# Start-up reordering of the first input tile: engine assignment and the edge-column waits before its moves

A Trainium2 kernel in raw Bass, reviewed for correctness before it was run.

## The reference

~~~python
import numpy as np
import jax
import jax.numpy as jnp
def _softmax(x, axis=-1):
    return jax.nn.softmax(x, axis=axis)
def _gelu(x):
    return jax.nn.gelu(x, approximate=True)
def _silu(x):
    return jax.nn.silu(x)
def _sigmoid(x):
    return jax.nn.sigmoid(x)
def _layernorm(x, axis=-1, eps=1e-05):
    m = jnp.mean(x, axis=axis, keepdims=True)
    v = jnp.var(x, axis=axis, keepdims=True)
    return (x - m) / jnp.sqrt(v + eps)
def _scatter_add(tgt, idx, src, axis=0):
    return tgt.at[idx].add(src)
def _segment_sum(src, seg, n):
    return jax.ops.segment_sum(src, seg, n)
kernel_name = 'mk_adaln_ffn_d1_seqx_r4_00b0e8'
def setup_inputs(seed: int=0):
    np.random.seed(seed)
    _w = jnp.asarray
    def _rec_inputs():
        import jax
        import jax.numpy as jnp
        _rk = jax.random.key(seed)
        x = -0.000125 + 0.9999 * jax.random.normal(jax.random.fold_in(_rk, 1), (32, 64, 1024), jnp.float32)
        _lenS = 64 - jax.random.randint(jax.random.fold_in(_rk, 7), (32,), 0, max(1, 64 // 4) + 1, jnp.int32)
        _lenS2 = 64 - jax.random.randint(jax.random.fold_in(_rk, 8), (32,), 0, max(1, 64 // 4) + 1, jnp.int32)
        cond_128 = 0.0061147 + 1.02565 * jax.random.normal(jax.random.fold_in(_rk, 11), (32, 128), jnp.float32)
        fside_S_0 = -0.022604 + 0.987366 * jax.random.normal(jax.random.fold_in(_rk, 12), (64,), jnp.float32)
        return (x, cond_128, fside_S_0)
    x, cond_128, fside_S_0 = _rec_inputs()
    def _L0_cond_setup():
        import jax, jax.numpy as jnp
        import numpy as np
        from jax import lax
        N, C_IN, L = (32, 64, 1024)
        C_OUT, K, GROUPS = (64, 9, 4)
        C_DIM, PAD, STRIDE = (128, 4, 1)
        key = jax.random.key(seed)
        k1, k2, k3, k4, k5 = jax.random.split(key, 5)
        x = jax.random.normal(k1, (N, C_IN, L), dtype=jnp.float32)
        c = jax.random.normal(k2, (N, C_DIM), dtype=jnp.float32)
        weight = jax.random.normal(k3, (C_OUT, C_IN // GROUPS, K), dtype=jnp.float32)
        c_weight = jax.random.normal(k4, (C_OUT, C_DIM), dtype=jnp.float32)
        bias = jax.random.normal(k5, (C_OUT,), dtype=jnp.float32)
        return {'x': x, 'c': c, 'weight': weight, 'c_weight': c_weight, 'bias': bias}
    _L0_cond_all = _L0_cond_setup()
    _L0_cond_in = {k: v for k, v in _L0_cond_all.items() if k in ('weight', 'c_weight')}
    del _L0_cond_all
    def _L0_ffn_setup():
        import jax, jax.numpy as jnp
        import numpy as np
        SCALE = 16.0 / 8.0
        key = jax.random.key(seed)
        ks = jax.random.split(key, 6)
        B, S, IN, OUT, E, R = (4, 512, 1024, 1024, 4, 8)
        x = jax.random.normal(ks[0], (B, S, IN), dtype=jnp.float32)
        W = jax.random.normal(ks[1], (OUT, IN), dtype=jnp.float32) * 0.02
        b = jax.random.normal(ks[2], (OUT,), dtype=jnp.float32) * 0.02
        A = jax.random.normal(ks[3], (E, R, IN), dtype=jnp.float32) * 0.02
        Bm = jax.random.normal(ks[4], (E, OUT, R), dtype=jnp.float32) * 0.02
        Wr = jax.random.normal(ks[5], (E, IN), dtype=jnp.float32) * 0.02
        return {'x': x, 'W': W, 'b': b, 'A': A, 'Bm': Bm, 'Wr': Wr}
    _L0_ffn_all = _L0_ffn_setup()
    _L0_ffn_in = {k: v for k, v in _L0_ffn_all.items() if k in ('W', 'b', 'A', 'Bm', 'Wr')}
    del _L0_ffn_all
    return {'x': x, 'cond_128': cond_128, 'fside_S_0': fside_S_0, 'L0_cond_weight': _L0_cond_in['weight'], 'L0_cond_c_weight': _L0_cond_in['c_weight'], 'L0_ffn_W': _L0_ffn_in['W'], 'L0_ffn_b': _L0_ffn_in['b'], 'L0_ffn_A': _L0_ffn_in['A'], 'L0_ffn_Bm': _L0_ffn_in['Bm'], 'L0_ffn_Wr': _L0_ffn_in['Wr']}
def reference(x, cond_128, fside_S_0, L0_cond_weight, L0_cond_c_weight, L0_ffn_W, L0_ffn_b, L0_ffn_A, L0_ffn_Bm, L0_ffn_Wr):
    import jax
    import jax.numpy as jnp
    def _L0_cond_ref(x, c, weight, c_weight, bias):
        import jax, jax.numpy as jnp
        import numpy as np
        from jax import lax
        N, C_IN, L = (32, 64, 1024)
        C_OUT, K, GROUPS = (64, 9, 4)
        C_DIM, PAD, STRIDE = (128, 4, 1)
        out = lax.conv_general_dilated(x, weight, window_strides=(STRIDE,), padding=[(PAD, PAD)], dimension_numbers=('NCH', 'OIH', 'NCH'), feature_group_count=GROUPS)
        ctx = jnp.einsum('nd,od->no', c, c_weight)
        out = out + ctx[:, :, None] + bias[None, :, None]
        return out
    def _L0_ffn_ref(x, W, b, A, Bm, Wr):
        import jax, jax.numpy as jnp
        import numpy as np
        SCALE = 16.0 / 8.0
        base_out = jnp.einsum('bsi,oi->bso', x, W) + b
        gates = jax.nn.softmax(jnp.einsum('bsi,ei->bse', x, Wr), axis=-1)
        proj_r = jnp.einsum('bsi,eri->bser', x, A)
        lora_out = jnp.einsum('bser,eor->bseo', proj_r, Bm)
        lora_mix = jnp.einsum('bse,bseo->bso', gates * SCALE, lora_out)
        return base_out + lora_mix
    x = x + _L0_ffn_ref(_L0_cond_ref(x, cond_128, L0_cond_weight, L0_cond_c_weight, fside_S_0), L0_ffn_W, L0_ffn_b, L0_ffn_A, L0_ffn_Bm, L0_ffn_Wr)
    return x
_drawn_inputs = setup_inputs
def setup_inputs(seed=0):
    import zlib
    import numpy as np
    out = dict(_drawn_inputs(seed))
    spreads = {}
    factors = {'L0_ffn_b': 30.598}
    for name, (base, spread) in spreads.items():
        noise = np.random.default_rng([zlib.crc32(name.encode()), seed]).standard_normal(out[name].shape)
        drawn = base * np.exp(spread * noise) if base else spread * noise
        out[name] = jnp.asarray(drawn.astype(out[name].dtype))
    for name, factor in factors.items():
        out[name] = (out[name] * factor).astype(out[name].dtype)
    return out
~~~

## The kernel before

This version passed the check below.

~~~python
from contextlib import ExitStack
import concourse.bass as bass
from concourse import mybir
F32 = mybir.dt.float32
F32R = mybir.dt.float32r
ALU = mybir.AluOpType
ACT = mybir.ActivationFunctionType
AX_X = mybir.AxisListType.X
P = 128
BANK = 512
Q = 32
UNROLL = 4
LORA_SCALE = 2.0
def adaln_ffn(nc, x, cond, bias, conv_w, c_weight, W, b, A, Bm, Wr, out):
    N, C, L = x.shape
    C_OUT, CI, K = conv_w.shape
    COND = cond.shape[1]
    M = W.shape[0]
    EXPERTS, RANK = A.shape[0], A.shape[1]
    G = C // CI
    O = C_OUT // G
    R = L // P
    HALF = R // 2
    PAIR = P // C
    TILES = N // PAIR
    ER = EXPERTS * RANK
    HEAD = EXPERTS + ER
    COLS = HEAD + M
    MT = M // P
    SPLIT = 354
    BOUNDS = [0, SPLIT, 2 * SPLIT, COLS]
    NB = len(BOUNDS) - 1
    W_NEED = [max(0, -(-(z - HEAD) // P)) for z in BOUNDS]
    GN = PAIR * G
    RB = BANK // P
    assert C == C_OUT and K == 2 * HALF + 1 and R * CI == P and R * O == P and PAIR == 2
    assert G * P == BANK and R == 2 * RB and COLS - 2 * SPLIT <= BANK
    AHEAD = 3
    TAIL = TILES - AHEAD
    JB = P // Q
    GB = G // 2
    R2 = Q // O
    W_BUFS = MT // 2
    DIAG = BANK // C_OUT
    assert (TAIL - 1) % UNROLL == 0 and R2 * JB == R
    G_HI, G_HI2, G_LO, ONES = 0, ER, 2 * ER, 3 * ER
    x_rows = x.rearrange("n c l -> (n c) l")
    out_rows = out.rearrange("n c l -> (n c) l")
    with ExitStack() as ctx:
        def sb(name, shape, dt=F32):
            return ctx.enter_context(nc.sbuf_tensor(name, shape, dt))
        def sem(name):
            return ctx.enter_context(nc.semaphore(name))
        x_sb = sb("x_sb", [P, UNROLL, L])
        y_sb = sb("y_sb", [P, 2, M])
        xr = sb("xr", [P, R, P + 1])
        xp = sb("xp", [P, PAIR, G, P + 1])
        xp_hi = sb("xp_hi", [P, PAIR, G, P + 1], F32R)
        xp_lo = sb("xp_lo", [P, PAIR, G, P + 1], F32R)
        ht = sb("ht", [P, JB, 2, PAIR * GB, Q])
        hq = sb("hq", [P, JB, 2 * PAIR * GB * Q])
        h32 = sb("h32", [P, R, P])
        h_hi = sb("h_hi", [P, 2, R, P], F32R)
        h_lo = sb("h_lo", [P, 2, R, P], F32R)
        w_hi = sb("w_hi", [P, R, COLS], F32R)
        w_lo = sb("w_lo", [P, R, COLS], F32R)
        w_nat = sb("w_nat", [P, W_BUFS, L])
        head_nat = sb("head_nat", [HEAD, L])
        toep_hi = sb("toep_hi", [P, 2, G, R, O], F32R)
        toep_lo = sb("toep_lo", [P, 2, G, R, O], F32R)
        band = sb("band", [C_OUT, R, 2, CI, R])
        conv_nat = sb("conv_nat", [C_OUT, CI * K])
        cond_nat = sb("cond_nat", [N, COND])
        cw_nat = sb("cw_nat", [C_OUT, COND])
        cond_t = sb("cond_t", [COND, N + C_OUT])
        bias_sb = sb("bias_sb", [N, C_OUT])
        shift = sb("shift", [N, C_OUT])
        shift_hi = sb("shift_hi", [N, C_OUT], F32R)
        shift_lo = sb("shift_lo", [N, C_OUT], F32R)
        diag_hi = sb("diag_hi", [N, DIAG, C_OUT], F32R)
        diag_lo = sb("diag_lo", [N, DIAG, C_OUT], F32R)
        shift_all = sb("shift_all", [P, N * C_OUT])
        ident = sb("ident", [P, P])
        ones = sb("ones", [N, P], F32R)
        bm_nat = sb("bm_nat", [P, MT, EXPERTS, RANK])
        b_nat = sb("b_nat", [P, MT])
        up_nat = sb("up_nat", [P, MT, P])
        up = sb("up", [P, M], F32R)
        gate = sb("gate", [P, 8])
        gates = sb("gates", [P, EXPERTS])
        mixed = sb("mixed", [P, ER])
        mix_parts = sb("mix_parts", [P, P])
        mix_t = sb("mix_t", [P, P], F32R)
        ps = ctx.enter_context(nc.psum_tensor("ps", [P, 8, BANK], F32))
        PREP = 2 * NB
        x_loaded = [sem(f"x_loaded{i}") for i in range(UNROLL)]
        y_free = [sem(f"y_free{i}") for i in range(2)]
        w_loaded = [sem(f"w_loaded{i}") for i in range(MT)]
        conv_loaded = sem("conv_loaded")
        cond_loaded = sem("cond_loaded")
        head_loaded = sem("head_loaded")
        up_loaded = sem("up_loaded")
        ident_ready = sem("ident_ready")
        pool_step = sem("pool_step")
        band_ready = sem("band_ready")
        edges_ready = sem("edges_ready")
        fill_step = sem("fill_step")
        up_parts = sem("up_parts")
        setup_done = sem("setup_done")
        act_took = sem("act_took")
        dve_took = sem("dve_took")
        w_hi_ready = sem("w_hi_ready")
        shift_step = sem("shift_step")
        diag_ready = sem("diag_ready")
        xr_ready = sem("xr_ready")
        xp_loaded = sem("xp_loaded")
        xp_rest_loaded = sem("xp_rest_loaded")
        xp_hi_ready = sem("xp_hi_ready")
        xp_lo_ready = sem("xp_lo_ready")
        conv_done = sem("conv_done")
        turned = sem("turned")
        hq_loaded = sem("hq_loaded")
        h_ready = sem("h_ready")
        h_hi_ready = sem("h_hi_ready")
        h_lo_ready = sem("h_lo_ready")
        head_done = sem("head_done")
        max_ready = sem("max_ready")
        exp_ready = sem("exp_ready")
        gate_step = sem("gate_step")
        mix_ready = sem("mix_ready")
        mix_turned = sem("mix_turned")
        mix_t_ready = sem("mix_t_ready")
        y_done = sem("y_done")
        y_ready = sem("y_ready")
        y_part_ready = sem("y_part_ready")
        GATE_STEPS = 5
        w = [[("w", (mt, half)) for half in range(2)] for mt in range(MT)]
        BEFORE_0 = w[0] + [("toep", 0), ("toep", 1)] + w[1] + [("cond", 0), ("ctx", 0), ("head", 0)] + w[2]
        BEFORE_1 = w[3] + w[4] + [("shift", 0)] + w[5]
        IN_P = w[6] + w[7] + [("shift", 1), ("up", 0), ("up", 1), ("shift", 2), ("shift", 3)]
        SETUP = BEFORE_0 + BEFORE_1 + IN_P
        BY_ACT = ("cond", "shift", "up")
        SPLIT_KINDS = ("w", "head", "toep")
        n_wide = len(BEFORE_0 + BEFORE_1)
        BANKS = [k % 6 if k < n_wide else NB + k % NB for k in range(len(SETUP))]
        def place(kind, index):
            return SETUP.index((kind, index))
        def setup_bank(k):
            return ps[:, BANKS[k], :]
        def taken(eng, k):
            mine = SETUP[k][0] in BY_ACT
            n = sum((kind in BY_ACT) == mine for kind, _ in SETUP[:k + 1])
            eng.wait_ge(act_took if mine else dve_took, n)
        def hi_count(k):
            return sum(kind in SPLIT_KINDS for kind, _ in SETUP[:k + 1])
        def loads(t, m):
            return (t - m) * (16 // UNROLL) + 16
        def frees(t, b):
            return (t - b) * 8 + 16
        block = ctx.enter_context(nc.Block())
        BY_SP = (5, 3)
        def move_x(eng, pairs=range(GN), sp_moves=True):
            for sg in pairs:
                eng.dma_start(xp[:, sg // G, sg % G, :], xr[sg * CI:(sg + 1) * CI, :, :]
                              ).then_inc(xp_loaded if sp_moves else xp_rest_loaded, 16)
        def x_moved(eng, t):
            if isinstance(t, int) and t < 2:
                eng.wait_ge(xp_loaded, 16 * sum(BY_SP[:t + 1]))
                eng.wait_ge(xp_rest_loaded, 16 * (GN * (t + 1) - sum(BY_SP[:t + 1])))
            else:
                eng.wait_ge(xp_loaded, 16 * (GN * (t - 1) + sum(BY_SP)))
        def move_h(eng):
            for q in range(JB):
                eng.dma_start(hq[:, q, :], ht[q * Q:(q + 1) * Q, :, :, :, :].rearrange("p j b c i -> p j (b c i)")
                              ).then_inc(hq_loaded, 16)
        def load_w(eng, mt):
            eng.dma_start(w_nat[:, mt % W_BUFS, :], W[mt * P:(mt + 1) * P, :]).then_inc(w_loaded[mt], 16)
        @block.sync
        def _(sp):
            def load_x(m, row):
                sp.dma_start(x_sb[:, m, :], x_rows[bass.ds(row, P), :]).then_inc(x_loaded[m], 16)
            def store(b, row):
                sp.dma_start(out_rows[bass.ds(row, P), :], y_sb[:, b, :]).then_inc(y_free[b], 16)
            load_x(0, 0)
            sp.dma_start(conv_nat[:], conv_w.rearrange("o c k -> o (c k)")).then_inc(conv_loaded, 16)
            sp.wait_ge(edges_ready, 5)
            sp.wait_ge(xr_ready, 1)
            move_x(sp, range(BY_SP[0]))
            load_x(1, P)
            sp.wait_ge(xr_ready, 2)
            sp.wait_ge(xp_lo_ready, 1)
            move_x(sp, range(BY_SP[1]))
            sp.wait_ge(turned, 2)
            move_h(sp)
            load_x(2, 2 * P)
            sp.wait_ge(xr_ready, 3)
            sp.wait_ge(xp_lo_ready, 2)
            move_x(sp)
            sp.wait_ge(turned, 4)
            sp.wait_ge(h_ready, 1)
            move_h(sp)
            def slot(t, m):
                if not isinstance(t, int) or t > 0:
                    sp.wait_ge(y_ready, t)
                    store((m + 1) % 2, (t - 1) * P)
                if not isinstance(t, int) or t + AHEAD < TILES:
                    load_x((m + AHEAD) % UNROLL, (t + AHEAD) * P)
                    sp.wait_ge(xr_ready, t + AHEAD + 1)
                    move_x(sp)
                if not isinstance(t, int) or t + 2 < TILES:
                    sp.wait_ge(turned, 2 * t + 6)
                    move_h(sp)
            slot(0, 0)
            with sp.Fori(0, (TAIL - 1) // UNROLL) as i:
                for k in range(UNROLL):
                    slot(i * UNROLL + (k + 1), (k + 1) % UNROLL)
            for t in range(TAIL, TILES):
                slot(t, t % UNROLL)
            for i in range(NB):
                a, z = max(BOUNDS[i], HEAD) - HEAD, BOUNDS[i + 1] - HEAD
                sp.wait_ge(y_part_ready, i + 1)
                sp.dma_start(out_rows[(TILES - 1) * P:TILES * P, a:z], y_sb[:, 1, a:z]).then_inc(y_free[1], 16)
            sp.wait_ge(y_free[0], 16 + 16 * TILES // 2)
            sp.wait_ge(y_free[1], 16 + 16 * (TILES // 2 - 1 + NB))
        @block.gpsimd
        def _(pool):
            nc.gpsimd.memset(ident[:], 0.0).then_inc(pool_step, 1)
            pool.wait_ge(pool_step, 1)
            nc.gpsimd.affine_select(out=ident[:], in_=ident[:], compare_op=ALU.not_equal, fill=1.0,
                                    base=0, pattern=[[-1, P]], channel_multiplier=1).then_inc(ident_ready, 1)
            pool.dma_start(cond_nat[:], cond).then_inc(cond_loaded, 16)
            pool.dma_start(cw_nat[:], c_weight).then_inc(cond_loaded, 16)
            pool.dma_start(bias_sb[:], bias.rearrange("(a o) -> a o", a=1).broadcast_to([N, C_OUT])).then_inc(cond_loaded, 16)
            pool.dma_start(head_nat[0:EXPERTS, :], Wr).then_inc(head_loaded, 16)
            pool.dma_start(head_nat[EXPERTS:HEAD, :], A.rearrange("e r l -> (e r) l")).then_inc(head_loaded, 16)
            pool.wait_ge(edges_ready, 5)
            pool.wait_ge(xr_ready, 1)
            move_x(pool, range(BY_SP[0], GN), sp_moves=False)
            x_moved(pool, 0)
            for mt in range(W_BUFS - 1, MT):
                if mt == MT - 2:
                    pool.wait_ge(hq_loaded, 16 * JB)
                if mt >= W_BUFS:
                    pool.wait_ge(setup_done, place("w", (mt - W_BUFS, 1)) + 1)
                load_w(pool, mt)
                if mt == MT - 3:
                    pool.wait_ge(xr_ready, 2)
                    pool.wait_ge(xp_lo_ready, 1)
                    move_x(pool, range(BY_SP[1], GN), sp_moves=False)
            for e in range(EXPERTS):
                pool.dma_start(bm_nat[:, :, e, :], Bm[e].rearrange("(m p) r -> p m r", p=P)).then_inc(up_loaded, 16)
            pool.dma_start(b_nat[:], b.rearrange("(m p) -> p m", p=P), allow_slow_non_contiguous=True).then_inc(up_loaded, 16)
        @block.tensor
        def _(pe):
            def turn(out_ap, in_ap):
                n = in_ap.shape[0]
                return pe.transpose(out_ap, in_ap, ident[0:n, 0:n])
            def convolve(b, n, unused):
                pe.wait_ge(xp_lo_ready, n)
                unused()
                out_b = ps[:, PREP + b, :].rearrange("p (s g j) -> p g s j", s=PAIR, g=GB)
                for gg in range(GB):
                    g = b * GB + gg
                    for i in range(2):
                        for lhs, rhs in ((toep_hi, xp_hi), (toep_lo, xp_hi), (toep_hi, xp_lo)):
                            last = pe.matmul(out_b[:, gg], lhs[:, i, g, :, :].rearrange("p r o -> p (r o)"),
                                             rhs[:, :, g, i:i + P],
                                             start=(i == 0 and lhs is toep_hi and rhs is xp_hi),
                                             stop=(i == 1 and rhs is xp_lo))
                last.then_inc(conv_done, 1)
            def product(buf, i, rs):
                a, z = BOUNDS[i], BOUNDS[i + 1]
                acc = ps[:, NB * buf + i, 0:z - a]
                for r in rs:
                    for lhs, rhs in ((h_hi, w_hi), (h_hi, w_lo), (h_lo, w_hi)):
                        last = pe.matmul(acc, lhs[:, buf, r, :], rhs[:, r, a:z],
                                         start=(r == 0 and lhs is h_hi and rhs is w_hi),
                                         stop=(r == R - 1 and lhs is h_lo))
                if rs[-1] == R - 1 and i == 0:
                    last.then_inc(head_done, 1)
            def lora_up(buf, banks):
                for i in banks:
                    a = max(BOUNDS[i], HEAD)
                    z = BOUNDS[i + 1]
                    pe.matmul(ps[:, NB * buf + i, a - BOUNDS[i]:z - BOUNDS[i]], mix_t[:], up[:, a - HEAD:z - HEAD],
                              start=False, stop=True, skip_group_check=True).then_inc(y_done, 1)
            def setup(k):
                kind, index = SETUP[k]
                bank = setup_bank(k)
                before = [n for n in range(k) if BANKS[n] == BANKS[k]]
                if before:
                    taken(pe, before[-1])
                if kind == "toep":
                    pe.wait_ge(band_ready, 2 * R)
                    for r in range(R):
                        last = turn(bank[:, r * C_OUT:(r + 1) * C_OUT],
                                    band[:, r, index, :, :].rearrange("p c l -> p (c l)"))
                elif kind == "cond":
                    pe.wait_ge(cond_loaded, 48)
                    turn(bank[:, 0:N], cond_nat[:])
                    last = turn(bank[:, N:N + C_OUT], cw_nat[:])
                elif kind == "ctx":
                    taken(pe, place("cond", 0))
                    last = pe.matmul(bank[0:N, 0:C_OUT], cond_t[:, 0:N], cond_t[:, N:N + C_OUT],
                                     start=True, stop=True)
                elif kind == "shift":
                    if index == 0:
                        pe.wait_ge(edges_ready, 4)
                    pe.wait_ge(diag_ready, 2 * index + 2)
                    for diag in (diag_hi, diag_lo):
                        last = pe.matmul(bank, ones[:], diag[:].rearrange("p n o -> p (n o)"),
                                         start=(diag is diag_hi), stop=(diag is diag_lo))
                elif kind == "head":
                    pe.wait_ge(head_loaded, 32)
                    src = head_nat[:].rearrange("p (j r) -> p r j", r=R)
                    for r in range(R):
                        last = turn(bank[:, r * HEAD:(r + 1) * HEAD], src[:, r, :])
                elif kind == "w":
                    mt, half = index
                    if half == 0:
                        pe.wait_ge(w_loaded[mt], 16)
                    src = w_nat[:, mt % W_BUFS, :].rearrange("p (j r) -> p r j", r=R)
                    for i in range(RB):
                        last = turn(bank[:, i * P:(i + 1) * P], src[:, half * RB + i, :])
                elif kind == "up":
                    if index == 0:
                        pe.wait_ge(up_parts, 5)
                    for i in range(MT // 2):
                        last = turn(bank[:, i * P:(i + 1) * P], up_nat[:, index * MT // 2 + i, :])
                last.then_inc(setup_done, 1)
            def keep_busy(count, lhs, rhs):
                for _ in range(count):
                    pe.matmul(ps[:, PREP + 1, 0:rhs.shape[1]], lhs, rhs, start=True, stop=True)
            pe.wait_ge(edges_ready, 4)
            keep_busy(22, ones[:], ones[:])
            pe.wait_ge(ident_ready, 1)
            for group in BEFORE_0:
                setup(place(*group))
            taken(pe, place("toep", 1))
            convolve(0, 1, lambda: None)
            convolve(1, 1, lambda: None)
            for group in BEFORE_1:
                setup(place(*group))
            pe.wait_ge(turned, 2)
            keep_busy(20, toep_hi[:, 0, 0, :, :].rearrange("p r o -> p (r o)"),
                      toep_hi[:, 0, :, :, :].rearrange("p g r o -> p (g r o)"))
            convolve(0, 2, lambda: None)
            convolve(1, 2, lambda: None)
            def tile(t, m):
                buf = m % 2
                first = isinstance(t, int) and t == 0
                ahead = not isinstance(t, int) or t + 2 < TILES
                at_setup = [(0, 2), (0, 4), (0, 6), (1, 0), (1, 1), (1, 4), (1, 5), (1, 7), (2, 3)]
                at_conv_0, at_conv_1, at_mix = ((1, 6), (2, 1), (2, 6)) if first else ((1, 2), (1, 5), (2, 3))
                at_up = (2, 7) if first else (2, 6)
                if isinstance(t, int) and t == TILES - 1:
                    at_mix, at_up = (2, 0), (2, 2)
                def bank_0_unused():
                    pe.wait_ge(turned, 2 * t + 3)
                    if not first:
                        pe.wait_ge(mix_t_ready, t)
                for i in range(NB):
                    if first:
                        taken(pe, place("w", (W_NEED[i + 1] - 1, 1)))
                    if first and i == 0:
                        taken(pe, place("shift", 0))
                        taken(pe, n_wide - 1)
                    if i == 0:
                        pe.wait_ge(h_lo_ready, t + 1)
                    for r in range(R):
                        product(buf, i, (r,))
                        if first and (i, r) in at_setup:
                            setup(place(*IN_P[at_setup.index((i, r))]))
                        if (i, r) == at_conv_0 and ahead:
                            convolve(0, t + 3, bank_0_unused)
                        if (i, r) == at_conv_1 and ahead:
                            convolve(1, t + 3, lambda: pe.wait_ge(turned, 2 * t + 4))
                        if (i, r) == at_mix:
                            if ahead:
                                pe.wait_ge(turned, 2 * t + 5)
                            pe.wait_ge(mix_ready, t + 1)
                            turn(ps[:, PREP, 0:P], mix_parts[:]).then_inc(mix_turned, 1)
                        if (i, r) == at_up:
                            if first:
                                taken(pe, place("up", 1))
                            pe.wait_ge(mix_t_ready, t + 1)
                            lora_up(buf, range(NB - 1))
                lora_up(buf, (NB - 1,))
            tile(0, 0)
            with pe.Fori(0, (TAIL - 1) // UNROLL) as i:
                for k in range(UNROLL):
                    tile(i * UNROLL + (k + 1), (k + 1) % UNROLL)
            for t in range(TAIL, TILES):
                tile(t, t % UNROLL)
        @block.scalar
        def _(act):
            for mt in range(W_BUFS - 1):
                load_w(act, mt)
            act.wait_ge(edges_ready, 1)
            nc.scalar.copy(gate[:, 0:1], gate[:, 1:2])
            def reorder_x(t, m):
                act.wait_ge(x_loaded[m], loads(t, m))
                src = x_sb[:, m, :].rearrange("p (b r) -> p r b", r=R)
                if isinstance(t, int) and t == 0:
                    nc.scalar.copy(xr[:, HALF:R, 0:P], src[:, 0:HALF, :]).then_inc(xr_ready, 1)
                else:
                    nc.scalar.copy(xr[:, 0:HALF, 1:P + 1], src[:, HALF:R, :])
                    nc.scalar.copy(xr[:, HALF:R, 0:P], src[:, 0:HALF, :]).then_inc(xr_ready, 1)
            def split_x(t):
                x_moved(act, t)
                if not isinstance(t, int) or t > 0:
                    act.wait_ge(conv_done, 2 * t)
                nc.scalar.copy(xp_hi[:], xp[:]).then_inc(xp_hi_ready, 1)
            def round_h(buf, t):
                act.wait_ge(h_ready, t + 1)
                nc.scalar.copy(h_hi[:, buf, :, :], h32[:]).then_inc(h_hi_ready, 1)
            def setup(k):
                kind, index = SETUP[k]
                bank = setup_bank(k)
                act.wait_ge(setup_done, k + 1)
                if kind == "toep":
                    nc.scalar.copy(toep_hi[:, index, :, :, :].rearrange("p g r o -> p r g o"),
                                   bank.rearrange("p (r g o) -> p r g o", r=R, g=G)).then_inc(w_hi_ready, 1)
                elif kind == "cond":
                    nc.scalar.copy(cond_t[:], bank[:, 0:N + C_OUT]).then_inc(act_took, 1)
                elif kind == "shift":
                    nc.scalar.copy(shift_all[:, index * BANK:(index + 1) * BANK], bank).then_inc(act_took, 1)
                elif kind == "head":
                    nc.scalar.copy(w_hi[:, :, 0:HEAD],
                                   bank[:, 0:R * HEAD].rearrange("p (r c) -> p r c", r=R)).then_inc(w_hi_ready, 1)
                elif kind == "w":
                    mt, half = index
                    a = HEAD + mt * P
                    nc.scalar.copy(w_hi[:, half * RB:(half + 1) * RB, a:a + P],
                                   bank.rearrange("p (r c) -> p r c", r=RB)).then_inc(w_hi_ready, 1)
                elif kind == "up":
                    nc.scalar.copy(up[:, index * BANK:(index + 1) * BANK], bank).then_inc(act_took, 1)
            def groups(names):
                for group in names:
                    if group[0] != "ctx":
                        setup(place(*group))
            reorder_x(0, 0)
            groups(BEFORE_0[:-4])
            split_x(0)
            groups(BEFORE_0[-4:])
            reorder_x(1, 1)
            groups(BEFORE_1)
            split_x(1)
            round_h(0, 0)
            reorder_x(2, 2)
            groups(IN_P[:5])
            split_x(2)
            groups(IN_P[5:-1])
            def tile(t, m):
                buf = m % 2
                if not isinstance(t, int) or 0 < t < TILES - 2:
                    split_x(t + 2)
                if not isinstance(t, int) or t + 1 < TILES:
                    round_h(1 - buf, t + 1)
                if not isinstance(t, int) or t + AHEAD < TILES:
                    reorder_x(t + AHEAD, (m + AHEAD) % UNROLL)
                if isinstance(t, int) and t == 0:
                    groups(IN_P[-1:])
                act.wait_ge(max_ready, t + 1)
                nc.scalar.activation(gate[:, 4:4 + EXPERTS], ps[:, NB * buf, 0:EXPERTS], ACT.Exp,
                                     bias=gate[:, 0:1], accum_out=gate[:, 1:2]).then_inc(exp_ready, 1)
                act.wait_ge(mix_turned, t + 1)
                nc.scalar.copy(mix_t[:], ps[:, PREP, 0:P]).then_inc(mix_t_ready, 1)
            tile(0, 0)
            with act.Fori(0, (TAIL - 1) // UNROLL) as i:
                for k in range(UNROLL):
                    tile(i * UNROLL + (k + 1), (k + 1) % UNROLL)
            for t in range(TAIL, TILES):
                tile(t, t % UNROLL)
        @block.vector
        def _(dve):
            def split_x(t):
                dve.wait_ge(xp_hi_ready, t + 1)
                nc.vector.tensor_tensor(xp_lo[:], xp[:], xp_hi[:].bitcast(F32), ALU.subtract).then_inc(xp_lo_ready, 1)
            def turn_conv(b, t):
                dve.wait_ge(conv_done, 2 * t + b + 1)
                nc.vector.transpose(ht[:, :, b, :, :].rearrange("p j c i -> p c j i"),
                                    ps[:, PREP + b, :].rearrange("p (c i j) -> p c j i", j=JB, i=Q)
                                    ).then_inc(turned, 1)
            def add_shift(t):
                if not isinstance(t, int) or t > 0:
                    dve.wait_ge(h_lo_ready, t)
                dve.wait_ge(hq_loaded, 16 * JB * (t + 1))
                width = PAIR * C_OUT
                add = shift_all[:, t * width:(t + 1) * width] if isinstance(t, int) else \
                    shift_all[:, bass.ds(t * width, width)]
                add = add.rearrange("p (q s b g o) -> p q b s g o", q=1, s=PAIR, b=2, g=GB)
                src = hq[:].rearrange("p q (b s g r o) -> p q b s g r o", b=2, s=PAIR, g=GB, r=R2)
                dst = h32[:].rearrange("p (q r) (s b g o) -> p q r b s g o", r=R2, s=PAIR, b=2, g=GB)
                for b in range(2):
                    for r in range(R2):
                        last = nc.vector.tensor_tensor(dst[:, :, r, b], src[:, :, b, :, :, r, :],
                                                       add[:, :, b].broadcast_to([P, JB, PAIR, GB, O]), ALU.add)
                last.then_inc(h_ready, 1)
            def split_h(buf, t):
                dve.wait_ge(h_hi_ready, t + 1)
                nc.vector.tensor_tensor(h_lo[:, buf, :, :], h32[:], h_hi[:, buf, :, :].bitcast(F32),
                                        ALU.subtract).then_inc(h_lo_ready, 1)
            def setup(k):
                kind, index = SETUP[k]
                bank = setup_bank(k)
                if kind == "ctx":
                    dve.wait_ge(setup_done, k + 1)
                    nc.vector.tensor_tensor(shift[:], bank[0:N, 0:C_OUT], bias_sb[:], ALU.add).then_inc(dve_took, 1)
                    taken(dve, k)
                    nc.vector.tensor_copy(shift_hi[:], shift[:]).then_inc(shift_step, 1)
                    dve.wait_ge(shift_step, 1)
                    nc.vector.tensor_tensor(shift_lo[:], shift[:], shift_hi[:].bitcast(F32),
                                            ALU.subtract).then_inc(shift_step, 1)
                elif kind == "toep":
                    dve.wait_ge(w_hi_ready, hi_count(k))
                    nc.vector.tensor_tensor(toep_lo[:, index, :, :, :].rearrange("p g r o -> p r g o"),
                                            bank.rearrange("p (r g o) -> p r g o", r=R, g=G),
                                            toep_hi[:, index, :, :, :].bitcast(F32).rearrange("p g r o -> p r g o"),
                                            ALU.subtract).then_inc(dve_took, 1)
                elif kind == "head":
                    dve.wait_ge(w_hi_ready, hi_count(k))
                    nc.vector.tensor_tensor(w_lo[:, :, 0:HEAD], bank[:, 0:R * HEAD].rearrange("p (r c) -> p r c", r=R),
                                            w_hi[:, :, 0:HEAD].bitcast(F32), ALU.subtract).then_inc(dve_took, 1)
                elif kind == "w":
                    mt, half = index
                    a = HEAD + mt * P
                    dve.wait_ge(w_hi_ready, hi_count(k))
                    rs = slice(half * RB, (half + 1) * RB)
                    nc.vector.tensor_tensor(w_lo[:, rs, a:a + P], bank.rearrange("p (r c) -> p r c", r=RB),
                                            w_hi[:, rs, a:a + P].bitcast(F32), ALU.subtract).then_inc(dve_took, 1)
            def diagonal(index):
                a = index * DIAG
                if index == 0:
                    dve.wait_ge(ident_ready, 1)
                    dve.wait_ge(shift_step, 2)
                else:
                    dve.wait_ge(setup_done, place("shift", index - 1) + 1)
                for part, diag in ((shift_hi, diag_hi), (shift_lo, diag_lo)):
                    nc.vector.tensor_tensor(
                        diag[:],
                        part[:].bitcast(F32).rearrange("p (n o) -> p n o", n=1).broadcast_to([N, DIAG, C_OUT]),
                        ident[0:N, a:a + DIAG].rearrange("p (n o) -> p n o", o=1).broadcast_to([N, DIAG, C_OUT]),
                        ALU.mult).then_inc(diag_ready, 1)
            def up_columns():
                bm = bm_nat[:].rearrange("p m e r -> p m (e r)")
                bb = b_nat[:].rearrange("p (m a) -> p m a", a=1)
                dve.wait_ge(up_loaded, 16 * (EXPERTS + 1))
                dve.wait_ge(fill_step, 4)
                nc.vector.tensor_copy(up_nat[:, :, G_HI:G_HI + ER].bitcast(F32R), bm).then_inc(up_parts, 1)
                nc.vector.tensor_copy(up_nat[:, :, G_LO:G_LO + ER].bitcast(F32R), bm).then_inc(up_parts, 1)
                nc.vector.tensor_copy(up_nat[:, :, ONES:ONES + 1].bitcast(F32R), bb).then_inc(up_parts, 1)
                dve.wait_ge(up_parts, 3)
                nc.vector.tensor_tensor(up_nat[:, :, G_HI2:G_HI2 + ER], bm, up_nat[:, :, G_HI:G_HI + ER],
                                        ALU.subtract).then_inc(up_parts, 1)
                nc.vector.tensor_tensor(up_nat[:, :, ONES + 1:ONES + 2], bb, up_nat[:, :, ONES:ONES + 1],
                                        ALU.subtract).then_inc(up_parts, 1)
            nc.vector.memset(gate[:], 0.0).then_inc(edges_ready, 1)
            nc.vector.memset(xr[:, 0:HALF, 0:1], 0.0).then_inc(edges_ready, 1)
            nc.vector.memset(xr[:, HALF:R, P:P + 1], 0.0).then_inc(edges_ready, 1)
            nc.vector.memset(ones[:].bitcast(F32), 1.0).then_inc(edges_ready, 1)
            nc.vector.memset(mix_parts[:, ONES:P], 0.0).then_inc(fill_step, 1)
            nc.vector.memset(band[:], 0.0).then_inc(fill_step, 1)
            dve.wait_ge(fill_step, 2)
            nc.vector.memset(mix_parts[:, ONES:ONES + 2], 1.0).then_inc(fill_step, 1)
            dve.wait_ge(x_loaded[0], 16)
            nc.vector.tensor_copy(xr[:, 0:HALF, 1:P + 1],
                                  x_sb[:, 0, :].rearrange("p (b r) -> p r b", r=R)[:, HALF:R, :]).then_inc(edges_ready, 1)
            taps = conv_nat[:].rearrange("p (c k) -> p c k", k=K)
            dve.wait_ge(conv_loaded, 16)
            for r in range(R):
                nc.vector.tensor_copy(band[:, r, 0, :, r:R], taps[:, :, 0:R - r]).then_inc(band_ready, 1)
                nc.vector.tensor_copy(band[:, r, 1, :, 0:r + 1], taps[:, :, R - r:K]).then_inc(band_ready, 1)
            nc.vector.memset(up_nat[:, :, ONES:P], 0.0).then_inc(fill_step, 1)
            nc.vector.memset(gates[:], 0.0).then_inc(y_free[0], 16)
            nc.vector.memset(mixed[:], 0.0).then_inc(y_free[1], 16)
            def groups(names):
                for group in names:
                    if group[0] not in BY_ACT:
                        setup(place(*group))
            groups(BEFORE_0[:-4])
            split_x(0)
            groups(BEFORE_0[-4:])
            turn_conv(0, 0)
            turn_conv(1, 0)
            diagonal(0)
            groups(BEFORE_1)
            taken(dve, place("shift", 0))
            add_shift(0)
            split_x(1)
            split_h(0, 0)
            turn_conv(0, 1)
            turn_conv(1, 1)
            diagonal(1)
            groups(IN_P[:4])
            up_columns()
            split_x(2)
            diagonal(2)
            def gating(buf, t):
                logits = ps[:, NB * buf, 0:EXPERTS]
                down = ps[:, NB * buf, EXPERTS:HEAD].rearrange("p (e r) -> p e r", e=EXPERTS)
                base = t * GATE_STEPS
                dve.wait_ge(head_done, t + 1)
                nc.vector.tensor_reduce(gate[:, 0:1], logits, AX_X, ALU.max, negate=True).then_inc(max_ready, 1)
                dve.wait_ge(exp_ready, t + 1)
                nc.vector.reciprocal(gate[:, 2:3], gate[:, 1:2]).then_inc(gate_step, 1)
                dve.wait_ge(gate_step, base + 1)
                nc.vector.tensor_scalar(gates[:], gate[:, 4:4 + EXPERTS], gate[:, 2:3], LORA_SCALE,
                                        ALU.mult, ALU.mult).then_inc(gate_step, 1)
                dve.wait_ge(gate_step, base + 2)
                nc.vector.tensor_tensor(mixed[:].rearrange("p (e r) -> p e r", e=EXPERTS), down,
                                        gates[:].rearrange("p (e r) -> p e r", r=1)
                                        .broadcast_to([P, EXPERTS, RANK]), ALU.mult).then_inc(gate_step, 1)
                dve.wait_ge(gate_step, base + 3)
                nc.vector.tensor_copy(mix_parts[:, G_HI:G_HI + ER].bitcast(F32R), mixed[:]).then_inc(gate_step, 1)
                nc.vector.tensor_copy(mix_parts[:, G_HI2:G_HI2 + ER].bitcast(F32R), mixed[:]).then_inc(gate_step, 1)
                dve.wait_ge(gate_step, base + 5)
                nc.vector.tensor_tensor(mix_parts[:, G_LO:G_LO + ER], mixed[:], mix_parts[:, G_HI:G_HI + ER],
                                        ALU.subtract).then_inc(mix_ready, 1)
            def finish(t, m, parts=False):
                buf = m % 2
                dve.wait_ge(y_free[buf], frees(t, buf))
                for i in range(NB):
                    a, z = max(BOUNDS[i], HEAD), BOUNDS[i + 1]
                    dve.wait_ge(y_done, NB * t + i + 1)
                    last = nc.vector.tensor_tensor(y_sb[:, buf, a - HEAD:z - HEAD],
                                                   ps[:, NB * buf + i, a - BOUNDS[i]:z - BOUNDS[i]],
                                                   x_sb[:, m, a - HEAD:z - HEAD], ALU.add)
                    if parts:
                        last.then_inc(y_part_ready, 1)
                if not parts:
                    last.then_inc(y_ready, 1)
            def tile(t, m):
                buf = m % 2
                first = isinstance(t, int) and t == 0
                if not first:
                    finish(t - 1, (m - 1) % UNROLL)
                if not isinstance(t, int) or 0 < t < TILES - 2:
                    split_x(t + 2)
                if not isinstance(t, int) or t + 1 < TILES:
                    add_shift(t + 1)
                if not isinstance(t, int) or t + 2 < TILES:
                    turn_conv(0, t + 2)
                if first:
                    diagonal(3)
                if not isinstance(t, int) or t + 1 < TILES:
                    split_h(1 - buf, t + 1)
                gating(buf, t)
                if not isinstance(t, int) or t + 2 < TILES:
                    turn_conv(1, t + 2)
            tile(0, 0)
            with dve.Fori(0, (TAIL - 1) // UNROLL) as i:
                for k in range(UNROLL):
                    tile(i * UNROLL + (k + 1), (k + 1) % UNROLL)
            for t in range(TAIL, TILES):
                tile(t, t % UNROLL)
            finish(TILES - 1, (TILES - 1) % UNROLL, parts=True)
_INS = ['x', 'cond_128', 'fside_S_0', 'L0_cond_weight', 'L0_cond_c_weight', 'L0_ffn_W', 'L0_ffn_b',
        'L0_ffn_A', 'L0_ffn_Bm', 'L0_ffn_Wr']
_OUTS = [((32, 64, 1024), 'float32')]
def kernel(**inputs):
    import numpy as _np
    import concourse.bacc as _bacc
    from concourse import mybir as _mybir
    from concourse.bass_utils import run_bass_kernel_spmd as _run
    nc = _bacc.Bacc("TRN2", target_bir_lowering=False, num_devices=1)
    arrays, args = {}, []
    for name in _INS:
        a = _np.ascontiguousarray(inputs[name])
        arrays[f"in_{name}_dram"] = a
        args.append(nc.dram_tensor(f"in_{name}_dram", a.shape, _mybir.dt.from_np(a.dtype), kind="ExternalInput").ap())
    for i, (shape, dtype) in enumerate(_OUTS):
        dt = _mybir.dt.from_np(_np.dtype(dtype))
        args.append(nc.dram_tensor(f"out_{i}_dram", shape, dt, kind="ExternalOutput").ap())
    adaln_ffn(nc, *args)
    r = _run(nc, [arrays], core_ids=[0])
    got = tuple(r.results[0][f"out_{i}_dram"] for i in range(len(_OUTS)))
    return got[0]
~~~

## The change

The first tile's reorder into `xr` was split between the Vector and Scalar engines; the change gives both halves to the Scalar engine, so tile 0 takes the same path as every later tile. The Vector engine no longer waits for the first load of `x` and can start on the convolution bands as soon as the taps arrive. The SP and Pool queues now wait for three counts of `edges_ready`, which cover the zeroed edge columns of `xr`, and take the body of the tile from `xr_ready`.

~~~diff
--- before.py
+++ after.py
@@ -182,9 +182,9 @@
             def store(b, row):
                 sp.dma_start(out_rows[bass.ds(row, P), :], y_sb[:, b, :]).then_inc(y_free[b], 16)
             load_x(0, 0)
             sp.dma_start(conv_nat[:], conv_w.rearrange("o c k -> o (c k)")).then_inc(conv_loaded, 16)
-            sp.wait_ge(edges_ready, 5)
+            sp.wait_ge(edges_ready, 3)
             sp.wait_ge(xr_ready, 1)
             move_x(sp, range(BY_SP[0]))
             load_x(1, P)
             sp.wait_ge(xr_ready, 2)
@@ -232,9 +232,9 @@
             pool.dma_start(cw_nat[:], c_weight).then_inc(cond_loaded, 16)
             pool.dma_start(bias_sb[:], bias.rearrange("(a o) -> a o", a=1).broadcast_to([N, C_OUT])).then_inc(cond_loaded, 16)
             pool.dma_start(head_nat[0:EXPERTS, :], Wr).then_inc(head_loaded, 16)
             pool.dma_start(head_nat[EXPERTS:HEAD, :], A.rearrange("e r l -> (e r) l")).then_inc(head_loaded, 16)
-            pool.wait_ge(edges_ready, 5)
+            pool.wait_ge(edges_ready, 3)
             pool.wait_ge(xr_ready, 1)
             move_x(pool, range(BY_SP[0], GN), sp_moves=False)
             x_moved(pool, 0)
             for mt in range(W_BUFS - 1, MT):
@@ -400,13 +400,10 @@
             nc.scalar.copy(gate[:, 0:1], gate[:, 1:2])
             def reorder_x(t, m):
                 act.wait_ge(x_loaded[m], loads(t, m))
                 src = x_sb[:, m, :].rearrange("p (b r) -> p r b", r=R)
-                if isinstance(t, int) and t == 0:
-                    nc.scalar.copy(xr[:, HALF:R, 0:P], src[:, 0:HALF, :]).then_inc(xr_ready, 1)
-                else:
-                    nc.scalar.copy(xr[:, 0:HALF, 1:P + 1], src[:, HALF:R, :])
-                    nc.scalar.copy(xr[:, HALF:R, 0:P], src[:, 0:HALF, :]).then_inc(xr_ready, 1)
+                nc.scalar.copy(xr[:, 0:HALF, 1:P + 1], src[:, HALF:R, :])
+                nc.scalar.copy(xr[:, HALF:R, 0:P], src[:, 0:HALF, :]).then_inc(xr_ready, 1)
             def split_x(t):
                 x_moved(act, t)
                 if not isinstance(t, int) or t > 0:
                     act.wait_ge(conv_done, 2 * t)
@@ -562,11 +559,8 @@
             nc.vector.memset(mix_parts[:, ONES:P], 0.0).then_inc(fill_step, 1)
             nc.vector.memset(band[:], 0.0).then_inc(fill_step, 1)
             dve.wait_ge(fill_step, 2)
             nc.vector.memset(mix_parts[:, ONES:ONES + 2], 1.0).then_inc(fill_step, 1)
-            dve.wait_ge(x_loaded[0], 16)
-            nc.vector.tensor_copy(xr[:, 0:HALF, 1:P + 1],
-                                  x_sb[:, 0, :].rearrange("p (b r) -> p r b", r=R)[:, HALF:R, :]).then_inc(edges_ready, 1)
             taps = conv_nat[:].rearrange("p (c k) -> p c k", k=K)
             dve.wait_ge(conv_loaded, 16)
             for r in range(R):
                 nc.vector.tensor_copy(band[:, r, 0, :, r:R], taps[:, :, 0:R - r]).then_inc(band_ready, 1)
~~~

## The check

The check is the build for the chip, then a run in the instruction-level simulator with its race detector on. The run must end, and the outputs must be finite and agree with the reference within bounds. The ways it can end:

A. it passes
B. a data race: two accesses to the same memory (SBUF, PSUM or DRAM) that nothing orders, a PSUM bank conflict among them
C. a semaphore race: a wait that different increments can meet, or an increment or clear that is not ordered with a wait and can change what the wait sees
D. deadlock or hang: instructions wait on each other for ever, whether the build finds the cycle, the simulator stops, or the run times out
E. NaN or inf turns up in an output or on the way
F. wrong values: finite, but they differ from the reference by more than the check allows
G. a read of memory that was never written or still holds another tile's data, or an access out of bounds
H. the build refuses the kernel: no space, an operand or instruction that the hardware rules do not allow, or a check of the builder such as low-precision accumulation
I. the chip stops the program with an error

## The review, before the run

**Count of `edges_ready`.** The Vector engine increments it after four memsets, in this order: `gate` (1), `xr[:, 0:HALF, 0:1]` (2), `xr[:, HALF:R, P:P + 1]` (3), `ones` (4). The fifth increment went away with the removed `tensor_copy`.
- The waits left are ACT at 1, SP and Pool at 3, and PE at 4 (before `keep_busy` and in `shift` 0). None asks for 5, so none hangs.
- All increments come from one engine in program order, so value 3 means exactly the first three memsets. Both edge columns are among them.
- Waiting on an intermediate value is not new: ACT at 1 and PE at 4 did so when the total was 5.

**`xr`, tile 0 (the place that deserves the least trust).** `move_x` reads `xr[sg * CI:(sg + 1) * CI, :, :]`, all 8 rows of 129 columns.
- Columns 1 to 128 of rows 0–3 and 0 to 127 of rows 4–7 now come from two ACT copies. Only the second carries `.then_inc(xr_ready, 1)`.
- ACT is a strict FIFO queue (the Trainium skill, "PSUM — Partial Sum Buffer"), so the second copy's increment follows the first copy. Tiles 1 to 15 already relied on this pair of copies.
- Column 0 of rows 0–3 and column 128 of rows 4–7 come from the memsets, covered by count 3.
- SP and Pool each hold both waits ahead of their moves: five pairs and three pairs, `GN` = 8. Every element is written and ordered before it is read.

**ACT copies against the edge memsets.** ACT waits only for `edges_ready` 1, so its first copy is unordered with the memset of `xr[:, 0:HALF, 0:1]`. The addresses interleave but are disjoint: offsets 0, 129, 258, 387 against 1–128, 130–257 and so on. The old code had the same situation between `xr[:, HALF:R, 0:P]` and the memset of column `P`, and it passed.

**`x_sb` slot 0.** DVE no longer waits on `x_loaded[0]` itself, yet `finish(0, 0)` reads `x_sb[:, 0, :]`.
- Order still reaches DVE: ACT waits for the load, copies, raises `xr_ready`; SP moves and raises `xp_loaded`; ACT's `split_x(0)` raises `xp_hi_ready`; DVE waits for that.
- Slots 1 to 3 always depended on such a chain.
- The reload of slot 0 sits in `slot(1, 1)` behind `y_ready` 1, after `finish(0, 0)` and after ACT's read. It cannot satisfy ACT's first wait of 16.

**Reuse of `xr`.** `reorder_x(1, 1)` follows `split_x(0)` on ACT. Its `x_moved` demands 16·5 on `xp_loaded` and 16·3 on `xp_rest_loaded`, so all eight reads of tile 0 are over.

**Lost side effects of count 5.** It also implied that `ones`, `mix_parts` and `band` had been filled. SP and Pool use none of them. PE takes `ones` from count 4, `band` from `band_ready` 16, and `mix_parts` from `mix_ready`. `up_columns` still sees four `fill_step` increments.

**Hang.** SP issues `load_x(0, 0)` and the `conv_nat` load before its first wait. DVE needs only `conv_loaded` for the bands. ACT needs `edges_ready` 1 and `x_loaded[0]`. There is no cycle.

**Values, shapes and build.** The moved copy has the same source `src[:, HALF:R, :]` and destination as the removed one. It is an fp32 ACT copy already built and run for later tiles. PSUM banks, matmul flags and the hi/lo splits are untouched.

Chances: A 96%, B 1.5%, C 0.5%, D 0.5%, E 0.2%, F 0.5%, G 0.4%, H 0.2%, I 0.2%.

Forecast: A

## The result

The version passed the check.

## Which parts matter

Each of these was run through the same check:

- the change without its part at lines 186 to 186 (from `sp.wait_ge(edges_ready, 5)`) of the kernel before: deadlocked ("DeadlockException: Deadlock detected! / simulate(): machine quiescent with 49 timeline(s) still parked — deadlock: /   core 0 I-1465: parked on SemWait { wait: SyncWait { sync_type: semaphore, id: 131, ant_name: Some("xp_loaded"), wait_mode: sem_ge_imm, wait_value: Some(80), wait_reg: None }, receive_overhead_ns: 4 }")
- the change without its part at lines 236 to 236 (from `pool.wait_ge(edges_ready, 5)`) of the kernel before: deadlocked ("DeadlockException: Deadlock detected! / simulate(): machine quiescent with 61 timeline(s) still parked — deadlock: /   core 0 I-1466: parked on SemWait { wait: SyncWait { sync_type: semaphore, id: 132, ant_name: Some("xp_rest_loaded"), wait_mode: sem_ge_imm, wait_value: Some(48), wait_reg: None }, receive_overhead_ns: 8 }")
- the change without its part at lines 404 to 408 (from `if isinstance(t, int) and t == 0:`) of the kernel before: read memory that it had not written, or went out of bounds ("RuntimeError: Attempt to read data for sbuf tensor xr (id: 8) accessed memory that's partially uninitialized")

## Why

**Every element of `xr` for tile 0 has a writer.** `move_x` reads `xr[sg * CI:(sg + 1) * CI, :, :]`, which is all 8 rows of 129 columns. With `HALF` = 4:
- The copy to `xr[:, 0:HALF, 1:P + 1]` fills rows 0–3, columns 1–128.
- The copy to `xr[:, HALF:R, 0:P]` fills rows 4–7, columns 0–127.
- Two memsets fill the remaining edges, column 0 of rows 0–3 and column 128 of rows 4–7.

One run decides that the first copy is needed. With the old tile-0 branch kept on ACT and the Vector `tensor_copy` gone, the simulator stopped with "sbuf tensor xr (id: 8) accessed memory that's partially uninitialized". In that mix nothing writes rows 0–3, columns 1–128 before the moves.

**The writes are ordered before the moves.** SP and Pool each hold two waits.
- `edges_ready` 3 covers the memsets of `gate` and of the two edge columns, which come first on one engine.
- `xr_ready` 1 is raised by the second ACT copy, which follows the first on the same engine.

A wait of 2 would leave column 128 of rows 4–7 unordered with the moves (not run).

**The waits match the new total.** `edges_ready` now ends at 4: `gate`, two edge columns, `ones`. A wait left at 5 can never be met, and two runs show it.

- *SP left at 5.* SP issues its two loads, then stops at `edges_ready` 5, ahead of `move_x(sp, range(BY_SP[0]))`. Those five moves would raise `xp_loaded` to 80. The waits for that value come after: Pool's `x_moved(pool, 0)` follows Pool's three moves, and ACT's `split_x(0)` follows `reorder_x(0, 0)`. The report shows a timeline parked on `xp_loaded` at 80. It does not name the engine of I-1465. `x_moved` issues its wait on `xp_rest_loaded` right after its wait on `xp_loaded`, and the id is one below I-1466, which the next run shows to be ACT's, so the ids point to ACT.
- *Pool left at 5.* Pool stops ahead of its three moves, which would raise `xp_rest_loaded` to 48. Pool's own wait for 48 lies behind the stop, so it is not reached. ACT's `split_x(0)` passes `xp_loaded` 80, which SP supplies, and then asks for 48. The parked wait on 48 is therefore ACT's.

In both runs DVE's `split_x(0)` needs `xp_hi_ready`, and PE's first `convolve` needs `xp_lo_ready`, so the stop spreads.

**The removed DVE wait on `x_loaded[0]` is replaced by a chain.** `finish(0, 0)` on DVE still reads `x_sb[:, 0, :]`. ACT waits for the load, copies and raises `xr_ready`. The moves then raise the counts that ACT's `split_x(0)` waits for. ACT raises `xp_hi_ready`, and DVE's `split_x(0)` waits for it before `finish`. The full version passed with the race detector on, which agrees with this.

**Disjoint neighbours.** ACT's first copy waits for `x_loaded[0]` and, of the memsets, for `edges_ready` 1 alone, so the memset of column 0 of rows 0–3 may overlap it in time. The words differ: offsets 0, 129, 258, 387 against 1–128, 130–257 and so on.

**What the evidence does not settle.** The change with the Vector copy left in was not among the runs shown. With that copy kept, DVE and ACT would write the same columns, and a wait of 3 would no longer cover the DVE copy. That points to a race (not run). Nothing shown says whether the change made the kernel faster.

## On a chip

No chip run is shown. The code rests on the second ACT copy's increment also covering the first copy; the Trainium skill's "PSUM — Partial Sum Buffer" page states that ScalarE's queue is strict FIFO and that an engine-attached increment fires on that instruction's completion, but shows no measurement of a DMA reading what an earlier copy wrote. Timing on the chip is not covered by anything shown.

## The review in hindsight

The forecast was right. Two steps decided it. The first was the recount of `edges_ready` to four increments, with every remaining wait listed: "None asks for 5, so none hangs." The two runs with one wait left at 5 both deadlocked, so this was the count that mattered.

The second was the column-by-column cover of `xr`, ending in "Every element is written and ordered before it is read." The run that kept the old tile-0 branch failed on exactly that buffer.

The review also followed the lost `x_loaded[0]` wait through ACT and the moves to DVE's `split_x(0)`, where a missing order would have been easy to overlook.

One step is thinner than it reads: "so the second copy's increment follows the first copy" is drawn from queue order alone. Its better support is the next sentence, that later tiles already used the same pair of copies in a version that passed.

## What to carry to other kernels

When an instruction that increments a semaphore is removed, recount the total and check every engine's wait against it; here one wait left above the total stopped the run, and the part of the report that is shown named a different semaphore further down the chain. When a write moves from one engine to another, add the new writer and remove the old one together, and check that every element the next DMA reads still has a writer. Also look for later reads that leaned on a wait removed with the old instruction, and name the chain that now orders them.
